# A change to a kernel

A Trainium2 kernel in raw Bass. Each change is traced through the code before it is run; then its result is given, and at the end why.

## The inputs

From the reference program:

~~~python
kernel_name = 'mk_audio_tower_d1_tok_audfeat256_r4_0cbbad'
~~~

The reference program's inputs, by name, type and shape:

~~~text
x: float32 [64, 1, 10240]
L0_tok_conv0_w: float32 [128, 1, 10]
L0_tok_conv0_b: float32 [128]
L0_tok_conv1_w: float32 [128, 128, 8]
L0_tok_conv1_b: float32 [128]
L0_tok_conv2_w: float32 [128, 128, 4]
L0_tok_conv2_b: float32 [128]
L0_tok_conv3_w: float32 [128, 128, 4]
L0_tok_conv3_b: float32 [128]
L0_tok_n0_w: float32 [128]
L0_tok_n0_b: float32 [128]
L0_tok_n1_w: float32 [128]
L0_tok_n1_b: float32 [128]
L0_tok_n2_w: float32 [128]
L0_tok_n2_b: float32 [128]
L0_tok_n3_w: float32 [128]
L0_tok_n3_b: float32 [128]
L0_tok_n4_w: float32 [128]
L0_tok_n4_b: float32 [128]
L0_tok_mlp_w1: float32 [128, 512]
L0_tok_mlp_b1: float32 [512]
L0_tok_mlp_w2: float32 [512, 512]
L0_tok_mlp_b2: float32 [512]
L0_tok_mlp_w3: float32 [512, 1]
L0_tok_mlp_b3: float32 [1]
L0_attn_wq: float32 [1024, 64]
L0_attn_wkv: float32 [128, 64]
L0_attn_wo: float32 [64, 1024]
L0_attn_q_norm_w: float32 [64]
L0_attn_k_norm_w: float32 [64]
L0_ffn_gamma: float32 [64]
L0_ffn_beta: float32 [64]
L0_ffn_Wr: float32 [64, 8]
L0_ffn_br: float32 [8]
L0_ffn_W1: float32 [8, 64, 128]
L0_ffn_b1: float32 [8, 128]
L0_ffn_W2: float32 [8, 128, 64]
L0_ffn_b2: float32 [8, 64]
~~~

## The kernel

This version passes the check below. Parts that the changes do not touch are left out, as marked.

~~~python
from contextlib import ExitStack, contextmanager
import numpy as np
import concourse.bass as bass
from concourse import mybir
F32 = mybir.dt.float32
BF16 = mybir.dt.bfloat16
F32R = mybir.dt.float32r
U32 = mybir.dt.uint32
ALU = mybir.AluOpType
ACT = mybir.ActivationFunctionType
AX_X = mybir.AxisListType.X
B = 64
L = 10240
C = 128
K0, ST0, PAD0 = 10, 5, 3
T0, T1, T2, T3 = 2048, 512, 256, 128
TN = T3 // 2
DMLP = 512
NH, DH = 16, 64
E, HID = 8, 128
# ... lines 21 to 23 left out
QUADS = B // 4
# ... lines 25 to 35 left out
PARAMS = ["b1", "b2", "b3", "g0", "g1", "g2", "g3", "g4", "e0", "e1", "e2", "e3", "e4"]
def offsets(table):
    at, out = 0, {}
    for name, n in table:
        out[name] = (at, n)
        at += n
    return out, at
# ... lines 43 to 49 left out
def audio_tower(nc, A, out):
    const_at, n_const = offsets(CONSTS)
    with ExitStack() as ctx:
        def sb(name, shape, dt=F32):
            return ctx.enter_context(nc.sbuf_tensor(name, shape, dt))
        def sem(name):
            return ctx.enter_context(nc.semaphore(name))
        ps = ctx.enter_context(nc.psum_tensor("ps", [128, 8, 512], F32))
        const = sb("const", [128, n_const])
        K = {name: const[:, a:a + n] for name, (a, n) in const_at.items()}
        par = sb("par", [128, len(PARAMS)])
        P_ = {name: par[:, n:n + 1] for n, name in enumerate(PARAMS)}
# ... lines 62 to 65 left out
        wo = sb("wo", [128, NH // 2, DH])
        qkw = sb("qkw", [128, 2 * DH])
        fcol = sb("fcol", [2 * DH, 2])
        fwr = sb("fwr", [2 * DH, E])
        fbr = sb("fbr", [128, E])
# ... lines 71 to 77 stand in the diff
        w123h, w123l = (sb(n, [128, 16, C], F32R) for n in ("w123h", "w123l"))
        onesr = sb("onesr", [128, 128], F32R)
        wmean = sb("wmean", [128, 16])
        w0mean = sb("w0mean", [GR, NG + 1])
        w0t = sb("w0t", [128, GR])
# ... lines 83 to 92 left out
        w0h, w0l = (raw.enter_context(nc.sbuf_tensor(n, [GR, NG, C], F32R)) for n in ("w0h", "w0l"))
        g0r = raw.enter_context(nc.sbuf_tensor("g0r", [GR, C], F32))
        w0 = raw.enter_context(nc.sbuf_tensor("w0", [GR, NG + 1, C], F32))
        w123 = raw.enter_context(nc.sbuf_tensor("w123", [128, 16, C], F32))
        ld_const = sem("ld_const")
        ld_conv = sem("ld_conv")
        ld_late = sem("ld_late")
        su_v = sem("su_v")
        su_p = sem("su_p")
        su_z = sem("su_z")
        ld_w0s = sem("ld_w0s")
        with nc.Block() as block:
            @block.sync
            def _(sp):
                sp.dma_start(const[:], A["const"]).then_inc(ld_const, 16)
                sp.dma_start(par[:], A["par"]).then_inc(ld_const, 16)
                sp.dma_start(w0[:], A["w0"]).then_inc(ld_const, 16)
                sp.dma_start(g0r[:], A["g0r"]).then_inc(ld_const, 16)
# ... lines 111 to 117 stand in the diff
                sp.wait_ge(su_z, 1)
                for j in range(TILES):
                    rows, groups = slice(j * SR, min((j + 1) * SR, GR)), slice(j * PER, min((j + 1) * PER, NG))
                    n = rows.stop - rows.start
                    for part, w in enumerate((w0h, w0h, w0l)):
                        sp.dma_start(w0s[part * SR:part * SR + n, groups, :].bitcast(F32), w[rows, groups, :].bitcast(F32)
                                     ).then_inc(ld_w0s, 16)
                sp.wait_ge(ld_w0s, 16 * 3 * TILES)
                sp.wait_ge(ld_late, 15 * 16)
            @block.gpsimd
            def _(po):
                po.memset(w0s[:].rearrange("p g c -> p (g c)").bitcast(F32), 0.0).then_inc(su_z, 1)
            @block.vector
            def _(ve):
                ve.memset(epsc[:, 0:1], EPS).then_inc(su_v, 1)
                ve.memset(epsc[:, 1:2], EPS_RMS).then_inc(su_v, 1)
                ve.wait_ge(ld_const, 64)
                ve.tensor_reduce(w0mean[:], w0[:], AX_X, ALU.add).then_inc(su_v, 1)
                ve.wait_ge(su_v, 3)
                ve.tensor_scalar(w0mean[:], w0mean[:], K["scaled"][0:GR, :], 1.0 / C, ALU.mult, ALU.mult
                                 ).then_inc(su_v, 1)
                ve.wait_ge(su_v, 4)
                ve.tensor_tensor(w0[:], w0[:], w0mean[:].unsqueeze(2).to_broadcast([GR, NG + 1, C]),
                                 ALU.subtract).then_inc(su_v, 1)
                ve.tensor_copy(identb[:], K["ident"]).then_inc(su_v, 1)
                ve.tensor_copy(maskb[:], K["mask"].unsqueeze(1).to_broadcast([128, 4, 128])).then_inc(su_v, 1)
# ... lines 144 to 146 left out
                ve.tensor_scalar(wmean[:], wmean[:], 1.0 / C, None, ALU.mult).then_inc(su_v, 1)
                ve.wait_ge(su_v, 9)
                ve.tensor_tensor(w123[:], w123[:], wmean[:].unsqueeze(2).to_broadcast([128, 16, C]),
                                 ALU.subtract).then_inc(su_v, 1)
                ve.wait_ge(su_p, 1)
                ve.tensor_copy(w0t[:], ps[:, 0, 0:GR]).then_inc(su_v, 1)
                ve.wait_ge(su_p, 2)
                ve.tensor_copy(bcen[:], ps[:, 1, 0:3]).then_inc(su_v, 1)
                ve.wait_ge(su_p, 3)
                ve.tensor_tensor(gram[:], ps[0:GR, 2, 0:GR], K["gmask"][0:GR, 0:GR], ALU.mult).then_inc(su_v, 1)
                ve.wait_ge(ld_late, 15 * 16)
                ve.scalar_tensor_tensor(out=wqk[:], in0=qkw[:, 0:DH], scalar=float(DH) ** -0.5,
                                        in1=qkw[:, DH:2 * DH], op0=ALU.mult, op1=ALU.mult).then_inc(su_v, 1)
                ve.tensor_tensor(w0[:, 0:NG, :], w0[:, 0:NG, :], g0r[:].unsqueeze(1).to_broadcast([GR, NG, C]), ALU.mult
                                 ).then_inc(su_v, 1)
                ve.wait_ge(su_v, 15)
                high, low = split(ve, w0h[:], w0l[:], w0[:, 0:NG, :])
                high().then_inc(su_v, 1)
                ve.wait_ge(su_v, 16)
                low().then_inc(su_v, 1)
                high, low = split(ve, w123h[:], w123l[:], w123[:])
# ... lines 168 to 170 left out
                ve.tensor_copy(onesr[:], K["ones"]).then_inc(su_v, 1)
                ve.wait_ge(su_v, 20)
            @block.tensor
            def _(pe):
                pe.wait_ge(ld_const, 64)
                pe.wait_ge(su_v, 5)
                pe.transpose(ps[:, 0, 0:GR], w0[:, NG, :], K["ident"][0:GR, 0:GR]).then_inc(su_p, 1)
                pe.matmul(ps[:, 1, 0:3], K["cmat"], par[:, 0:3], start=True, stop=True).then_inc(su_p, 1)
# ... lines 179 to 188 stand in the diff
            with ExitStack() as phase:
                def phase_sem(name):
                    handle = phase.enter_context(nc.semaphore(name))
                    numbers.append(handle.num)
                    return handle
# ... lines 194 to 198 left out
        with ExitStack() as tok:
            V["h3"] = tok.enter_context(nc.sbuf_tensor("h3", [128, B * T3], F32))
            with phase_semaphores() as phase_sem:
                conv_phase(nc, A, V, phase_sem)
            V["h4"] = tok.enter_context(nc.sbuf_tensor("h4", [128, B, TN], F32))
            with phase_semaphores() as phase_sem:
                importance_pool_phase(nc, V, phase_sem)
                attention_phase(nc, V, phase_sem)
            ffn_phase(nc, V, out, sem)
def conv_phase(nc, A, V, sem):
    ps, K, P_, epsc, bcen = V["ps"], V["K"], V["P"], V["epsc"], V["bcen"]
    w0s, w123h, w123l, onesr = (V[n] for n in ("w0s", "w123h", "w123l", "onesr"))
    gram, h3 = V["gram"], V["h3"]
    Y0, YA, YB, Y2, Y3, VB, XB = 0, 2, 3, 4, 5, 6, 7
    CHUNK = 2 * GC
    with ExitStack() as ctx:
        def sb(name, shape, dt=F32):
            return ctx.enter_context(nc.sbuf_tensor(name, shape, dt))
# ... lines 217 to 219 left out
        xs = gx
# ... lines 221 to 233 left out
        s_zero = sem("s_zero")
        ld_x = [sem("ld_x0"), sem("ld_x1")]
        st_x = [sem("st_x0"), sem("st_x1")]
        s_u, s_gx, s_v, s_ln0, s_r0, s_xs, s_xh, s_xl = (sem("s_" + n) for n in (
            "u", "gx", "v", "ln0", "r0", "xs", "xh", "xl"))
        s_c0, s_h0h, s_h0l = sem("s_c0"), sem("s_h0h"), sem("s_h0l")
        s_pad0 = [sem("s_pad0a"), sem("s_pad0b")]
        s_y = {s: sem("s_y" + s) for s in NORMS}
        s_sq = {s: sem("s_sq" + s) for s in NORMS}
        s_sqh = {s: sem("s_sqh" + s) for s in NORMS}
        s_sql = {s: sem("s_sql" + s) for s in NORMS}
        s_var = {s: sem("s_var" + s) for s in NORMS}
        s_ln = {s: sem("s_ln" + s) for s in NORMS}
        s_rs = {s: sem("s_rs" + s) for s in NORMS}
        s_yn = {s: sem("s_yn" + s) for s in NORMS}
        s_act = {s: sem("s_act" + s) for s in NORMS}
        s_hh = {s: sem("s_hh" + s) for s in ("1a", "1b", "2")}
        s_hl = {s: sem("s_hl" + s) for s in ("1a", "1b", "2")}
        s_pad1 = sem("s_pad1")
        s_pad2 = sem("s_pad2")
# ... lines 254 to 261 left out
        with nc.Block() as block:
            @block.sync
            def _(sp):
                def load(i):
                    if i >= 2:
                        sp.wait_ge(s_xs, i - 1)
                    sp.dma_start(x8[:, i % 2, :], A["x8"][i * GR:(i + 1) * GR, :]).then_inc(ld_x[i % 2], 16)
                def stack(i):
                    sp.wait_ge(s_xl, i + 1)
                    if i == 0:
                        sp.wait_ge(s_zero, 1)
                    if i >= 2:
                        sp.wait_ge(s_c0, 4 * (i - 1))
# ... lines 275 to 287 left out
            def _(pe):
# ... lines 289 to 315 left out
                def conv1(row, part):
                    s = "1" + "ab"[row]
                    def f(i):
# ... lines 319 to 322 left out
                        for t in range(4 * part, 4 * part + 4):
                            a, q = t // 4, t % 4
                            at = q * PH0 + a
# ... lines 326 to 330 left out
                def conv23(s, hh, hl, w_at, n_out, padded):
                    def f(i):
# ... lines 333 to 335 left out
                        for t in range(4):
                            at = (t % 2) * (n_out + 1) + t // 2
# ... lines 338 to 357 left out
            def _(ac):
# ... lines 359 to 379 left out
                def rsqrt(s):
                    def f(i):
                        ac.wait_ge(s_var[s], i + 1)
                        ac.activation(rs[s][:], ps[:, VB, 0:WIDTH[s]], ACT.Ln, bias=epsc[:, 0:1],
                                      scale=1.0 / (C - 1)).then_inc(s_ln[s], 1)
# ... lines 385 to 387 left out
                def rsqrt0(i):
# ... lines 389 to 391 left out
                    ac.activation(r0[:], ps[0:GR, XB, :], ACT.Ln, bias=K["eps0"][0:GR, :]).then_inc(s_ln0, 1)
# ... lines 393 to 400 left out
                def relu3(i):
                    ac.wait_ge(s_yn["3"], i + 1)
                    ac.activation(h3[:, i * 2 * T3:(i + 1) * 2 * T3], rs["3"][:], ACT.Relu, bias=P_["e3"],
                                  scale=P_["g3"]).then_inc(s_act["3"], 1)
# ... lines 405 to 410 left out
            def _(ve):
# ... lines 412 to 419 left out
                def scaled(i):
# ... lines 421 to 423 left out
                    ve.tensor_tensor(xs[:], x8[:, i % 2, :], r0[:], ALU.mult).then_inc(s_xs, 1)
# ... lines 425 to 514 left out
def importance_pool_phase(nc, V, sem):
    ps, K, P_, epsc = V["ps"], V["K"], V["P"], V["epsc"]
    h3, cs, h4, mv, rstd = V["h3"], V["cs"], V["h4"], V["mv"], V["rstd"]
    mw1, mw2, mcol = V["mw1"], V["mw2"], V["mcol"]
    NT = 4 * T3
    ZB, WB, IB, TB, PB = (0, 1), (2, 3), 4, 5, (6, 7)
    GROUPS = ((0, 4), (4, 7), (7, 10), (10, 13), (13, 16))
# ... lines 522 to 538 left out
    with ExitStack() as ctx:
        def sb(name, shape, dt=F32):
            return ctx.enter_context(nc.sbuf_tensor(name, shape, dt))
        w1h, w1l = (sb(n, [128, DMLP], F32R) for n in ("mw1h", "mw1l"))
# ... lines 543 to 562 left out
        S = {n: sem("m_" + n) for n in names}
        with nc.Block() as block:
            @block.tensor
            def _(pe):
# ... lines 567 to 571 left out
                def layer1(i, m):
# ... lines 573 to 577 left out
                    at = slice(m * 128, (m + 1) * 128)
                    three_passes(pe, ps[:, ZB[m % 2], :], w1h[:, at], w1l[:, at], xh[:, i % 2, :], xl[:, i % 2, :],
                                 True, True).then_inc(S["l1"], 1)
                def layer2(i, m):
# ... lines 582 to 586 left out
                    at = slice(m * 128, (m + 1) * 128)
# ... lines 588 to 613 left out
                def turn(i):
                    turn_bank_free()
                    for r in range(4):
                        at = (4 * i + r) * T3
# ... lines 618 to 620 left out
                def pool(i):
                    g, k = home[i]
                    if k == 0 and g >= 1:
                        pe.wait_ge(S["wx"], GROUPS[g][0])
# ... lines 625 to 628 left out
                    for r in range(4):
                        at = (2 * (k % 2) + r // 2) * C
# ... lines 631 to 633 left out
                def back(i):
# ... lines 635 to 638 left out
                    last.then_inc(S["xt"], 1)
# ... lines 640 to 660 left out
            def _(ac):
# ... lines 662 to 680 left out
                def rsqrt(g):
                    a, b = GROUPS[g]
                    at = slice(2 * a, 2 * b)
# ... lines 684 to 687 left out
                    ac.activation(pr[:, at], pl[:, at], ACT.Exp, scale=-0.5).then_inc(S["pr"], 1)
                def keep_turned(i):
# ... lines 690 to 692 left out
                    ac.activation(hT[:, i % 2, :], ps[:, TB, :], ACT.Copy).then_inc(S["hT"], 1)
                def relu(i):
                    ac.wait_ge(S["xt"], i + 1)
                    ac.activation(h4[:, 4 * i:4 * i + 4, :], ps[:, TB, 0:2 * C].rearrange("p (r n) -> p r n", r=4),
                                  ACT.Relu, bias=P_["e4"], scale=P_["g4"]).then_inc(S["h4"], 1)
# ... lines 698 to 716 left out
                ac.wait_ge(S["mv"], QUADS)
                ac.activation(lrs[:], mv[:, :, 1], ACT.Ln, bias=epsc[:, 0:1]).then_inc(S["all"], 1)
# ... lines 719 to 722 left out
            def _(ve):
# ... lines 724 to 751 left out
                def sigmoid(g):
                    at = slice(4 * GROUPS[g][0], 4 * GROUPS[g][1])
                    ve.wait_ge(S["ex"], g + 1)
                    ve.tensor_scalar(ex[:, at], ex[:, at], 1.0, None, ALU.add).then_inc(S["imp"], 1)
                    ve.wait_ge(S["imp"], 5 * g + 1)
                    ve.reciprocal(impn[:, at], ex[:, at]).then_inc(S["imp"], 1)
                    ve.wait_ge(S["imp"], 5 * g + 2)
                    ve.tensor_scalar(imp[:, at], impn[:, at], EPS, None, ALU.add).then_inc(S["imp"], 1)
                def share(g):
                    a, b = GROUPS[g]
                    at = slice(4 * a, 4 * b)
                    ve.wait_ge(S["tot"], g + 1)
                    ve.reciprocal(rtot[:, at], ps[:, IB, B:B + 4 * (b - a)]).then_inc(S["imp"], 1)
# ... lines 765 to 773 left out
                def stats(i):
# ... lines 775 to 778 left out
                    for n in range(2):
                        at = (2 * (k % 2) + n) * C
# ... lines 781 to 786 left out
                def whiten(i):
                    g, k = home[i]
                    ve.wait_ge(S["pr"], g + 1)
                    if i >= 2:
                        ve.wait_ge(S["xt"], i - 1)
                    for n in range(2):
                        at, p = (2 * (k % 2) + n) * C, 2 * i + n
# ... lines 794 to 860 left out
def attention_phase(nc, V, sem):
    ps, K, epsc = V["ps"], V["K"], V["epsc"]
    h4, mv, rstd = V["h4"], V["mv"], V["rstd"]
    wqkv, wo, wqk, identb, maskb = V["wqkv"], V["wo"], V["wqk"], V["identb"], V["maskb"]
    T, QK, HH = C, NH * DH, NH // 2
    NT = 4 * T
    half = DH // 2
    SB, QB, QT, TB, OB, XB = (0, 1), (3, 4), 2, 5, 6, 7
# ... lines 869 to 894 left out
    with ExitStack() as ctx:
        def sb(name, shape, dt=F32):
            return ctx.enter_context(nc.sbuf_tensor(name, shape, dt))
# ... lines 898 to 927 left out
        yt = sb("ayt", [T, 4, DH])
# ... lines 929 to 933 left out
        S = {n: sem("a_" + n) for n in names}
        with nc.Block() as block:
            @block.tensor
            def _(pe):
# ... lines 938 to 942 left out
                def x_t(q):
# ... lines 944 to 948 left out
                    last.then_inc(S["xt"], 1)
                    readers.append(("xa", q + 1))
                def k_v(q):
                    x_bank_free()
                    pe.wait_ge(S["xa"], q + 1)
# ... lines 954 to 968 left out
                def project(m):
# ... lines 970 to 972 left out
                    if i % 4 == 0:
                        pe.wait_ge(S["xa"], i // 4 + 1)
# ... lines 975 to 1039 left out
                pe.wait_ge(S["set"], 3)
# ... lines 1041 to 1062 left out
            def _(ve):
# ... lines 1064 to 1116 left out
                def residual(q):
# ... lines 1118 to 1122 left out
                    ve.tensor_tensor(yt[:], turned[:, :, 0, :], h, ALU.add).then_inc(S["yt"], 1)
                    ve.wait_ge(S["yt"], q + 1)
                    ve.tensor_tensor(h, turned[:, :, 1, :], yt[:], ALU.add).then_inc(S["res"], 1)
# ... lines 1126 to 1136 left out
                ve.memset(kT[:], 0.0).then_inc(S["set"], 1)
                high, low = split(ve, wh[:], wl[:], wqkv[:])
                high().then_inc(S["set"], 1)
                ve.wait_ge(S["set"], 2)
                low().then_inc(S["set"], 1)
                ve.wait_ge(S["set"], 3)
# ... lines 1143 to 1163 left out
            def _(ac):
                def keep_x(q):
                    ac.wait_ge(S["xt"], q + 1)
# ... lines 1167 to 1169 left out
                    ac.activation(xT[:, q % 2, :], ps[:, XB, :], ACT.Copy).then_inc(S["xa"], 1)
                def rms_k(q):
                    ac.wait_ge(S["kss"], q + 1)
                    ac.activation(kln[:], kss[:], ACT.Ln, bias=epsc[:, 1:2], scale=1.0 / DH).then_inc(S["kln"], 1)
# ... lines 1174 to 1202 left out
                def keep_q(m):
# ... lines 1204 to 1207 left out
                    ac.activation(qT[:, i % 2, 4 * h:4 * h + 4, :], ps[:, QT, :].rearrange("p (h t) -> p h t", h=4),
                                  ACT.Copy).then_inc(S["qT"], 1)
                def exps(n):
# ... lines 1211 to 1215 left out
                    for h in range(4):
                        head = 4 * k + h
                        last = ac.activation(pb[:, i % 2, head, :], ps[:, SB[n % 2], h * T:(h + 1) * T], ACT.Exp,
                                             bias=mx[:, k, h:h + 1], accum_out=sm[:, i % 2, head:head + 1])
                    last.then_inc(S["ex"], 1)
                def keep_o(m):
# ... lines 1222 to 1225 left out
                    ac.activation(oT[:, i // 4 % 2, 4 * h:4 * h + 4, i % 4, :],
                                  ps[:, OB, :].rearrange("p (h t) -> p h t", h=4), ACT.Copy).then_inc(S["oT"], 1)
                def keep_y(q):
# ... lines 1229 to 1231 left out
                    ac.activation(ysb[:], ps[:, XB, :], ACT.Copy).then_inc(S["y"], 1)
# ... lines 1233 to 1252 left out
                ac.wait_ge(S["mv"], QUADS)
                ac.activation(lrs[:], mv[:, :, 1], ACT.Ln, bias=epsc[:, 0:1]).then_inc(S["all"], 1)
# ... lines 1255 to 1258 left out
            def _(po):
                def normal_x(q, n):
                    items = slice(4 * q, 4 * q + 4)
                    if n == 0:
                        if q >= 1:
                            po.wait_ge(S["xp"], 3 * q - 1)
                        po.tensor_tensor(xc[:], h4[:, items, :], mv[:, items, 0].unsqueeze(2).to_broadcast([T, 4, DH]),
                                         ALU.subtract).then_inc(S["xp"], 1)
                    elif n == 1:
                        po.wait_ge(S["xp"], 3 * q + 1)
                        if q >= 1:
                            po.wait_ge(S["xn"], q)
                        po.tensor_tensor(xf[:], xc[:], rstd[:, items].unsqueeze(2).to_broadcast([T, 4, DH]), ALU.mult
                                         ).then_inc(S["xp"], 1)
                    high, low = split(po, xn[:, q % 2, :, 0, :], xn[:, q % 2, :, 1, :], xf[:])
                    if n == 2:
                        po.wait_ge(S["xp"], 3 * q + 2)
                        if q >= 2:
                            po.wait_ge(S["xt"], q - 1)
                        high().then_inc(S["xp"], 1)
                    elif n == 3:
                        po.wait_ge(S["xp"], 3 * q + 3)
# ... lines 1281 to 1336 left out
                    if u in at_kmul:
                        scale_k(at_kmul[u])
                    if u in at_kn:
                        weigh_k(at_kn[u])
# ... lines 1341 to 1354 stand in the diff
        w1s = sb("fw1s", [2 * DH, E, HID])
        w1h, w1l = (sb(n, [2 * DH, E, HID], F32R) for n in ("fw1h", "fw1l"))
        wrs = sb("fwrs", [2 * DH, E])
        wr2 = sb("fwr2", [2 * DH, 2 * E], F32R)
# ... lines 1359 to 1365 stand in the diff
        rt = sb("frt", [T, B])
# ... lines 1367 to 1373 stand in the diff
        eq = sb("feq", [T, GI, E])
        tg = sb("ftg", [T, GI, E])
        m1, m2, i1, i2, df, th = (sb("f" + n, [T, GI]) for n in ("m1", "m2", "i1", "i2", "df", "th"))
        hot = sb("fhot", [T, 2, GI, E])
        w12 = sb("fw12", [T, 2, GI])
# ... lines 1379 to 1397 stand in the diff
                copied = {"xa": 0, "gc": 0}
                def bank_a_free():
                    for name, n in copied.items():
                        if n:
                            pe.wait_ge(S[name], n)
                def prep(q):
                    bank_a_free()
                    pe.wait_ge(S["xs"], q + 1)
                    for r in range(4):
                        last = pe.transpose(ps[:, AB, r * T:(r + 1) * T],
                                            xs[:, q % 2, r, :, :].rearrange("p a d -> p (a d)").bitcast(F32), K["ident"])
                    last.then_inc(S["xt"], 1)
                    copied["xa"] += 1
                def logits(q):
                    pe.wait_ge(S["xa"], q + 1)
                    if q >= 4:
# ... lines 1414 to 1420 stand in the diff
                    bank_a_free()
                    pe.wait_ge(S["wts"], q // 4 + 1)
                    for r in range(4):
                        last = pe.transpose(ps[:, AB, r * T:(r + 1) * T],
                                            gst[:, 4 * (q % 4) + r, :, :].rearrange("p a e -> p (a e)").bitcast(F32),
                                            K["ident"])
                    last.then_inc(S["gt"], 1)
                    copied["gc"] += 1
                def up(q, e):
# ... lines 1430 to 1452 stand in the diff
                        e = 2 * p + odd
                        last = pe.matmul(ps[DH * odd:DH * odd + DH, YB, :], fw2[:, e, :], hw[:, e % 4, :],
                                         start=False, stop=(p == NP - 1), skip_group_check=True)
                    last.then_inc(S["down"], 1)
                def turn(q):
                    pe.wait_ge(S["yc"], q + 1)
                    if q >= 1:
                        pe.wait_ge(S["fin"], q)
                    for r in range(4):
                        last = pe.transpose(ps[:, TB, r * T:(r + 1) * T], ysb[:, q % 2, r * T:(r + 1) * T], K["ident"])
                    last.then_inc(S["ft"], 1)
                for e in range(E):
# ... lines 1465 to 1488 stand in the diff
                        turn(q - 1)
                down(QUADS - 1, NP - 1)
                turn(QUADS - 1)
            @block.scalar
# ... lines 1493 to 1510 stand in the diff
                    if q >= 2:
                        ac.wait_ge(S["ft"], q - 1)
                    ac.activation(ysb[:, q % 2, :], ps[:, YB, :], ACT.Copy).then_inc(S["yc"], 1)
                def tanh(g):
                    ac.wait_ge(S["df"], g + 1)
                    ac.activation(th[:], df[:], ACT.Tanh, scale=0.5).then_inc(S["th"], 1)
                ac.preload_act_table_set("natural_log_exp_and_others")
                ac.wait_ge(S["r"], 2)
                ac.activation(rr[:], rt[:], ACT.Ln, bias=epsc[:, 0:1]).then_inc(S["r"], 1)
                ac.wait_ge(S["r"], 3)
                ac.activation(rr[:], rr[:], ACT.Exp, scale=-0.5).then_inc(S["r"], 1)
                ac.preload_act_table_set("gelu_and_others")
                for q in range(4):
# ... lines 1524 to 1529 stand in the diff
                        keep_x(prep_t[s - 1])
                    if s - 1 in gate_t:
                        keep_gates(gate_t[s - 1])
                    if s in gating and gating[s][1] == 4:
                        tanh(gating[s][0])
                    gelu(q, 2 * p)
                    if p == 1 and q >= 1:
                        keep_y(q - 1)
                    gelu(q, 2 * p + 1)
                keep_y(QUADS - 1)
            @block.vector
            def _(ve):
                chain = [0]
                def step(instruction):
                    chain[0] += 1
                    return instruction.then_inc(S["gch"], 1)
                def settled():
                    ve.wait_ge(S["gch"], chain[0])
                riota = K["riota"].unsqueeze(1).to_broadcast([T, GI, E])
                def wide(x):
                    return x[:].unsqueeze(2).to_broadcast([T, GI, E])
                def gate_part(g, n):
                    if n == 0:
                        ve.wait_ge(S["lg"], 4 * (g + 1))
                        pair = ps[:, LB, 0:GI * 2 * E].rearrange("p (i e) -> p i e", i=GI)
# ... lines 1555 to 1557 left out
                        ve.tensor_tensor(lg[:], pair[:, :, E:2 * E], lga[:], ALU.add).then_inc(S["lr"], 1)
                        ve.wait_ge(S["lr"], g + 1)
                    elif n == 1:
                        step(ve.tensor_reduce(m1[:], lg[:], AX_X, ALU.max))
                        settled()
                        step(ve.tensor_tensor(eq[:], lg[:], wide(m1), ALU.is_equal))
# ... lines 1564 to 1566 left out
                    elif n == 2:
# ... lines 1568 to 1571 left out
                        step(ve.scalar_tensor_tensor(out=l2[:], in0=hot[:, 0, :, :], scalar=-3.0e38, in1=lg[:],
                                                     op0=ALU.mult, op1=ALU.add))
                        settled()
                    elif n == 3:
                        step(ve.tensor_reduce(m2[:], l2[:], AX_X, ALU.max))
                        settled()
                        if g >= 1:
                            ve.wait_ge(S["th"], g)
                        ve.tensor_tensor(df[:], m1[:], m2[:], ALU.subtract).then_inc(S["df"], 1)
# ... lines 1581 to 1589 left out
                    elif n == 5:
                        ve.wait_ge(S["th"], g + 1)
                        ve.tensor_scalar(w12[:, 0, :], th[:], 0.5, 0.5, ALU.mult, ALU.add)
                        step(ve.tensor_scalar(w12[:, 1, :], th[:], -0.5, 0.5, ALU.mult, ALU.add))
# ... lines 1594 to 1596 left out
                    else:
                        step(ve.tensor_tensor(wf[:], hot[:, 0, :, :], hot[:, 1, :, :], ALU.add))
                        settled()
                        if g >= 1:
                            ve.wait_ge(S["gt"], 4 * g)
# ... lines 1602 to 1607 stand in the diff
                        low().then_inc(S["wts"], 1)
# ... lines 1609 to 1618 stand in the diff
                    turned = ps[:, TB, :].rearrange("p (r a d) -> p r a d", r=4, a=2)
                    ve.tensor_tensor(yt[:], turned[:, :, 0, :], h4[:, 4 * q:4 * q + 4, :], ALU.add).then_inc(S["yt"], 1)
                    ve.wait_ge(S["yt"], q + 1)
                    if q >= 2:
                        ve.wait_ge(stored[q % 2], 16 * (q // 2))
                    ve.tensor_tensor(yo[:, q % 2, :, :], turned[:, :, 1, :], yt[:], ALU.add).then_inc(S["fin"], 1)
                ve.tensor_copy(betab[:], fcol[0:DH, 1:2].to_broadcast([DH, T])).then_inc(S["set"], 1)
                ve.tensor_tensor(rt[:], rstd[:], rstd[:], ALU.mult).then_inc(S["r"], 1)
                ve.wait_ge(S["r"], 1)
# ... lines 1628 to 1634 stand in the diff
                rhigh, rlow = split(ve, wr2[:, 0:E], wr2[:, E:2 * E], wrs[:])
# ... lines 1636 to 1648 stand in the diff
                ve.tensor_tensor(rr[:], rr[:], rstd[:], ALU.mult).then_inc(S["r"], 1)
                ve.wait_ge(S["sp"], 1)
                ve.tensor_tensor(b1p[:], ps[:, AB, 0:E], fb1[:], ALU.add)
                ve.tensor_tensor(brp[:], ps[:, LB, 0:E], fbr[:], ALU.add).then_inc(S["set"], 1)
                for n in range(7):
                    gate_part(0, n)
                for s in range(SLOTS):
                    q, p = s // NP, s % NP
                    mult(q, 2 * p)
                    if s in gating:
                        gate_part(*gating[s])
# ... lines 1660 to 1662 left out
                finish(QUADS - 1)
            @block.gpsimd
            def _(po):
                po.memset(gst[:].rearrange("t i a e -> t (i a e)").bitcast(F32), 0.0).then_inc(S["gz"], 1)
                po.wait_ge(S["r"], 5)
                for q in range(QUADS):
                    if q >= 2:
                        po.wait_ge(S["xt"], q - 1)
                    if q >= 1:
                        po.wait_ge(S["xs"], q)
                    items = slice(4 * q, 4 * q + 4)
                    po.tensor_tensor(xc[:], h4[:, items, :], mv[:, items, 0].unsqueeze(2).to_broadcast([T, 4, DH]),
                                     ALU.subtract).then_inc(S["xp"], 1)
                    po.wait_ge(S["xp"], 3 * q + 1)
                    po.tensor_tensor(xn[:], xc[:], rr[:, items].unsqueeze(2).to_broadcast([T, 4, DH]), ALU.mult
                                     ).then_inc(S["xp"], 1)
                    po.wait_ge(S["xp"], 3 * q + 2)
                    high, low = split(po, xs[:, q % 2, :, 0, :], xs[:, q % 2, :, 1, :], xn[:])
                    high().then_inc(S["xp"], 1)
                    po.wait_ge(S["xp"], 3 * q + 3)
# ... lines 1683 to 1689 stand in the diff
                    sp.wait_ge(s, 16 * (QUADS // 2))
def shape_constants():
    i, j = np.arange(128)[:, None], np.arange(128)[None, :]
    same = (i // KR == j // KR) & (i < GR) & (j < GR) & (i % KR <= K0) & (j % KR <= K0)
    freqs = (np.float32(10000.0) ** (np.float32(-2.0) * np.arange(DH // 2, dtype=np.float32) / np.float32(DH)))
    theta = np.arange(128, dtype=np.float32)[:, None] * freqs.astype(np.float32)[None, :]
    cos, sin = np.cos(theta), np.sin(theta)
    cols = {"ident": i == j, "cmat": (i == j) - 1.0 / C,
            "gmask": same / (C - 1.0), "blkones": same, "tri": i <= j, "stri": i < j,
            "ones": np.ones((128, 128)), "mask": np.where(j <= i, 0.0, -1e30),
            "iota": np.broadcast_to(np.arange(TN), (128, TN)),
            "ropec": np.concatenate([cos, cos], 1), "ropes": np.concatenate([-sin, sin], 1),
            "eps0": np.where(i % KR <= K0, EPS, 1.0), "scaled": (i % KR <= K0) * 1.0,
            "riota": np.broadcast_to(E - np.arange(E), (128, E))}
    return np.concatenate([np.asarray(cols[n], np.float32) for n, _ in CONSTS], 1)
def patch_index():
    g, k, c = np.arange(NG)[:, None, None], np.arange(K0)[None, :, None], np.arange(GC)[None, None, :]
# ... lines 1707 to 1709 left out
    s = np.abs(s)
    return np.where(s >= L, 2 * (L - 1) - s, s)
def kernel(**inputs):
    import concourse.bacc as _bacc
    from concourse.bass_utils import run_bass_kernel_spmd as _run
    a = {n.replace("L0_", ""): np.asarray(v) for n, v in inputs.items()}
    x = a["x"].reshape(B, L)
    x8 = np.ones((PAIRS, NG, KR, 2, GC), np.float32)
    x8[:, :, 0:K0] = x[:, patch_index()].reshape(PAIRS, 2, NG, K0, GC).transpose(0, 2, 3, 1, 4)
    f0 = np.concatenate([a["tok_conv0_w"].reshape(C, K0).T, a["tok_conv0_b"].reshape(1, C), a["tok_n0_b"].reshape(1, C)],
                        0)
    w0 = np.zeros((NG, KR, NG + 1, C), np.float32)
# ... lines 1722 to 1725 left out
    par = np.stack([a[f"tok_conv{n}_b"] for n in (1, 2, 3)] + [a[f"tok_n{n}_w"] for n in range(5)]
                   + [a[f"tok_n{n}_b"] for n in range(5)], 1)
    mcol = np.concatenate([a["tok_mlp_b1"].reshape(4, 128).T, a["tok_mlp_b2"].reshape(4, 128).T,
                           a["tok_mlp_w3"].reshape(4, 128).T,
                           np.broadcast_to(a["tok_mlp_b3"].reshape(1, 1), (128, 1))], 1)
# ... lines 1731 to 1737 stand in the diff
        "par": par,
        "w0": w0.reshape(GR, NG + 1, C),
        "g0r": np.tile(np.concatenate([np.broadcast_to(a["tok_n0_w"], (K0 + 1, C)), np.ones((1, C), np.float32)], 0),
                       (NG, 1)),
        "w123": np.concatenate(taps, 1),
# ... lines 1743 to 1745 left out
        "wqkv": np.concatenate([np.concatenate([wq.T, wkv[0:DH][halves].T, wkv[DH:].T], 1)] * 2, 0),
        "wo": a["attn_wo"].T.reshape(NH // 2, 2 * DH, DH).transpose(1, 0, 2),
        "qkw": np.broadcast_to(np.concatenate([a["attn_q_norm_w"][halves], a["attn_k_norm_w"][halves]]), (128, 2 * DH)),
        "fcol": np.tile(np.stack([a["ffn_gamma"], a["ffn_beta"]], 1), (2, 1)),
        "fwr": np.tile(a["ffn_Wr"], (2, 1)),
        "fbr": np.broadcast_to(a["ffn_br"], (128, E)),
# ... lines 1752 to 1758 stand in the diff
    nc = _bacc.Bacc("TRN2", target_bir_lowering=False, num_devices=1)
    A = {}
    for name in list(arrays):
# ... lines 1762 to 1767 stand in the diff
    return r.results[0]["out"]
~~~

## The check

Each version is built for the chip and then run in the instruction-level simulator with its race detector on. The run must end, and the outputs must be finite and agree with the reference within bounds. A version can fail by a data race, a semaphore race, a deadlock, NaN or inf, wrong values, a read of memory that it has not written, or a refusal by the build. The simulator fills memory that was never written with NaN and refuses most reads of bytes that still belong to an earlier tile.

## Change 1, to the kernel above

~~~diff
--- before.py
+++ after.py
@@ -71,7 +71,6 @@
         fw1 = sb("fw1", [2 * DH, E, HID])
         fb1 = sb("fb1", [HID, E])
         fw2 = sb("fw2", [HID, E, DH])
-        fsel = sb("fsel", [128, E, HID])
         fb2 = sb("fb2", [128, 2 * DH])
         fmask = sb("fmask", [128, 2])
         w0s = sb("w0s", [3 * SR, NG, C], F32R)
@@ -111,7 +110,7 @@
                 sp.dma_start(w123[:], A["w123"]).then_inc(ld_conv, 16)
                 for dst, name in ((mw1, "mw1"), (mw2, "mw2"), (mcol, "mcol"), (wqkv, "wqkv"), (wo, "wo"),
                                   (qkw, "qkw"), (fcol, "fcol"), (fwr, "fwr"), (fbr, "fbr"), (fw1, "fw1"),
-                                  (fb1, "fb1"), (fw2, "fw2"), (fsel, "fsel"), (fb2, "fb2"),
+                                  (fb1, "fb1"), (fw2, "fw2"), (fb2, "fb2"),
                                   (fmask, "fmask")):
                     sp.dma_start(dst[:], A[name]).then_inc(ld_late, 16)
                 sp.wait_ge(su_v, 17)
@@ -179,10 +178,10 @@
                 pe.wait_ge(su_v, 11)
                 pe.matmul(ps[0:GR, 2, 0:GR], w0t[:], w0t[:], start=True, stop=True).then_inc(su_p, 1)
         raw.close()
-        V = dict(ps=ps, K=K, P=P_, w0s=w0s, w123h=w123h, w123l=w123l, onesr=onesr,
+        V = dict(gates=A["gates"], ps=ps, K=K, P=P_, w0s=w0s, w123h=w123h, w123l=w123l, onesr=onesr,
                  gram=gram, bcen=bcen, epsc=epsc, mw1=mw1, mw2=mw2, mcol=mcol,
                  cs=cs, mv=mv, rstd=rstd, wqkv=wqkv, wo=wo, wqk=wqk, identb=identb, maskb=maskb, fcol=fcol, fwr=fwr,
-                 fbr=fbr, fw1=fw1, fb1=fb1, fw2=fw2, fsel=fsel, fb2=fb2, fmask=fmask)
+                 fbr=fbr, fw1=fw1, fb1=fb1, fw2=fw2, fb2=fb2, fmask=fmask)
         @contextmanager
         def phase_semaphores():
             numbers = []
@@ -1341,14 +1340,15 @@
 def ffn_phase(nc, V, out, sem):
     ps, K, epsc = V["ps"], V["K"], V["epsc"]
     h4, mv, rstd = V["h4"], V["mv"], V["rstd"]
-    fcol, fwr, fbr, fw1, fb1, fw2, fsel, fb2, fmask = (V[n] for n in (
-        "fcol", "fwr", "fbr", "fw1", "fb1", "fw2", "fsel", "fb2", "fmask"))
+    fcol, fwr, fbr, fw1, fb1, fw2, fb2, fmask = (V[n] for n in (
+        "fcol", "fwr", "fbr", "fw1", "fb1", "fw2", "fb2", "fmask"))
     T, NT = C, 4 * C
     NP = E // 2
     SLOTS = NP * QUADS
     GI = 16
     GROUPS = B // GI
-    U, G, YB, AB, LB, TB = (0, 1), (2, 3), 4, 5, 6, 7
+    U, YB, AB, LB, TB = (0, 1, 2, 3), 4, 5, 6, 7
+    GROW = 4 * E
     with ExitStack() as ctx:
         def sb(name, shape, dt=F32):
             return ctx.enter_context(nc.sbuf_tensor(name, shape, dt))
@@ -1359,7 +1359,6 @@
         betab = sb("fbetab", [DH, T])
         b1p = sb("fb1p", [HID, E])
         brp = sb("fbrp", [T, E])
-        selr = sb("fselr", [128, E, HID], F32R)
         b2h, b2l, bst = (sb(n, [128, 2 * DH], F32R) for n in ("fb2h", "fb2l", "fbst"))
         b2m = sb("fb2m", [128, 2 * DH])
         rr = sb("frr", [T, B])
@@ -1367,7 +1366,7 @@
         xc = sb("fxc", [T, 4, DH])
         xn = sb("fxn", [T, 4, DH])
         xs = sb("fxs", [T, 2, 4, 2, DH], F32R)
-        xa = sb("fxa", [2 * DH, QUADS, NT], F32R)
+        xa = sb("fxa", [2 * DH, 8, NT], F32R)
         lga = sb("flga", [T, GI, E])
         lg = sb("flg", [T, GI, E])
         l2 = sb("fl2", [T, GI, E])
@@ -1379,19 +1378,23 @@
         wf = sb("fwf", [T, GI, E])
         gst = sb("fgst", [T, GI, 16, E], F32R)
         gT = sb("fgT", [128, 2, NT], F32R)
+        gF = sb("fgF", [64, 2, NT])
+        gb = V["h3"][:].rearrange("p (b e t) -> p b e t", b=2, e=E)
         hg = sb("fhg", [HID, 4, NT])
         hw = sb("fhw", [HID, 4, NT])
         ysb = sb("fysb", [2 * DH, 2, NT])
         yt = sb("fyt", [T, 4, DH])
         yo = sb("fyo", [T, 2, 4, DH])
-        names = ("set", "sp", "r", "xp", "xs", "xt", "xa", "lg", "lr", "gch", "df", "th", "wts", "gt", "gc", "up",
-                 "gelu", "gate", "mult", "gz", "down", "yc", "ft", "fin", "yt")
+        names = ("set", "sp", "r", "xp", "xs", "xt", "xa", "lg", "lr", "gch", "df", "th", "wts", "gt", "gc", "gf", "up",
+                 "gelu", "mult", "gz", "down", "yc", "ft", "fin", "yt")
         S = {n: sem("f_" + n) for n in names}
         stored = [sem("stored0"), sem("stored1")]
+        kept = sem("f_kept")
+        spread = [sem("f_spread0"), sem("f_spread1")]
         out_v = out.rearrange("b t d -> t b d")
-        prep_t = {16 * (g - 1) + s: 4 * g + k for g in range(1, GROUPS) for k, s in enumerate((0, 1, 3, 4))}
-        gate_t = {4 * q - 2: q for q in range(1, QUADS)}
-        gating = {16 * (g - 1) + 7 + n: (g, n) for g in range(1, GROUPS) for n in range(7)}
+        prep_t = {16 * (g - 1) + k: 4 * g + k for g in range(1, GROUPS) for k in range(4)}
+        gate_t = {4 * q - 5: q for q in range(2, QUADS)}
+        gating = {16 * (g - 1) + 4 + n: (g, n) for g in range(1, GROUPS) for n in range(7)}
         with nc.Block() as block:
             @block.tensor
             def _(pe):
@@ -1414,7 +1417,7 @@
                         pe.wait_ge(S["lr"], q // 4)
                     for r in range(4):
                         at = (4 * (q % 4) + r) * 2 * E
-                        last = pe.matmul(ps[:, LB, at:at + 2 * E], xa[:, q, r * T:(r + 1) * T], wr2[:], start=True,
+                        last = pe.matmul(ps[:, LB, at:at + 2 * E], xa[:, q % 8, r * T:(r + 1) * T], wr2[:], start=True,
                                          stop=True, skip_group_check=True)
                     last.then_inc(S["lg"], 1)
                 def gates(q):
@@ -1430,23 +1433,16 @@
                     i = E * q + e
                     if e == 0:
                         pe.wait_ge(S["xa"], q + 1)
-                    if i >= 2:
-                        pe.wait_ge(S["gelu"], i - 1)
-                    pe.matmul(ps[:, U[e % 2], :], w1h[:, e, :], xa[:, q, :], start=True, stop=False)
-                    pe.matmul(ps[:, U[e % 2], :], w1l[:, e, :], xa[:, q, :], start=False, stop=True
+                    if i >= 4:
+                        pe.wait_ge(S["gelu"], i - 3)
+                    pe.matmul(ps[:, U[e % 4], :], w1h[:, e, :], xa[:, q % 8, :], start=True, stop=False)
+                    pe.matmul(ps[:, U[e % 4], :], w1l[:, e, :], xa[:, q % 8, :], start=False, stop=True
                               ).then_inc(S["up"], 1)
-                def gate(q, e):
-                    i = E * q + e
-                    if e == 0:
-                        pe.wait_ge(S["gc"], q + 1)
-                    if i >= 2:
-                        pe.wait_ge(S["mult"], i - 1)
-                    pe.matmul(ps[:, G[e % 2], :], selr[:, e, :], gT[:, q % 2, :], start=True, stop=True
-                              ).then_inc(S["gate"], 1)
                 def down(q, p):
                     if p == 0:
                         if q >= 1:
                             pe.wait_ge(S["yc"], q)
+                        pe.wait_ge(S["gc"], q + 1)
                         pe.matmul(ps[:, YB, :], bst[:], gT[:, q % 2, :], start=True, stop=False, skip_group_check=True)
                     pe.wait_ge(S["mult"], E * q + 2 * p + 2)
                     for odd in range(2):
@@ -1465,24 +1461,24 @@
                     pe.matmul(ps[:, AB, e:e + 1], fw1[0:DH, e, :], fcol[0:DH, 1:2], start=True, stop=True)
                 pe.wait_ge(S["set"], 1)
                 pe.matmul(ps[:, LB, 0:E], betab[:], fwr[0:DH, :], start=True, stop=True).then_inc(S["sp"], 1)
-                pe.wait_ge(S["set"], 9)
+                pe.wait_ge(S["set"], 8)
                 for q in range(4):
                     prep(q)
                     if q >= 1:
                         logits(q - 1)
                 logits(3)
                 gates(0)
+                gates(1)
                 for s in range(SLOTS):
                     q, p = s // NP, s % NP
                     for e in (2 * p, 2 * p + 1):
                         up(q, e)
-                        gate(q, e)
                     if s >= 1:
                         down((s - 1) // NP, (s - 1) % NP)
                     if s in prep_t:
                         prep(prep_t[s])
-                    if s - 2 in prep_t:
-                        logits(prep_t[s - 2])
+                    if s - 1 in prep_t:
+                        logits(prep_t[s - 1])
                     if s in gate_t:
                         gates(gate_t[s])
                     if p == 1 and q >= 1:
@@ -1493,18 +1489,24 @@
             def _(ac):
                 def keep_x(q):
                     ac.wait_ge(S["xt"], q + 1)
-                    ac.activation(xa[:, q, :], ps[:, AB, :], ACT.Copy).then_inc(S["xa"], 1)
+                    if q >= 8:
+                        ac.wait_ge(S["up"], E * (q - 7))
+                        ac.wait_ge(S["lg"], q - 7)
+                    ac.activation(xa[:, q % 8, :], ps[:, AB, :], ACT.Copy).then_inc(S["xa"], 1)
                 def keep_gates(q):
                     ac.wait_ge(S["gt"], q + 1)
                     if q >= 2:
-                        ac.wait_ge(S["down"], NP * (q - 1))
+                        ac.wait_ge(kept, 16 * (q - 1))
+                    ac.activation(gF[GROW:GROW + E, q % 2, :], ps[GROW:GROW + E, AB, :], ACT.Copy).then_inc(S["gf"], 1)
+                    if q >= 2:
+                        ac.wait_ge(S["down"], NP * (q - 2) + 1)
                     ac.activation(gT[:, q % 2, :], ps[:, AB, :], ACT.Copy).then_inc(S["gc"], 1)
                 def gelu(q, e):
                     i = E * q + e
                     ac.wait_ge(S["up"], i + 1)
                     if i >= 4:
                         ac.wait_ge(S["mult"], i - 3)
-                    ac.activation(hg[:, e % 4, :], ps[:, U[e % 2], :], ACT.Gelu, bias=b1p[:, e:e + 1]
+                    ac.activation(hg[:, e % 4, :], ps[:, U[e % 4], :], ACT.Gelu, bias=b1p[:, e:e + 1]
                                   ).then_inc(S["gelu"], 1)
                 def keep_y(q):
                     ac.wait_ge(S["down"], NP * (q + 1))
@@ -1524,6 +1526,7 @@
                     keep_x(q)
                 tanh(0)
                 keep_gates(0)
+                keep_gates(1)
                 for s in range(SLOTS):
                     q, p = s // NP, s % NP
                     if s - 1 in prep_t:
@@ -1602,6 +1605,7 @@
                         else:
                             ve.wait_ge(S["gz"], 1)
                         twice = wf[:].unsqueeze(2).to_broadcast([T, GI, 2, E])
+                        ve.tensor_copy(gst[:, :, 4, :].bitcast(F32), wf[:])
                         high, low = split(ve, gst[:, :, 0:4:2, :], gst[:, :, 1:4:2, :], twice)
                         step(high())
                         settled()
@@ -1609,10 +1613,11 @@
                 def mult(q, e):
                     i = E * q + e
                     ve.wait_ge(S["gelu"], i + 1)
-                    ve.wait_ge(S["gate"], i + 1)
+                    if e == 0:
+                        ve.wait_ge(spread[q % 2], 16 * (q // 2 + 1))
                     if i >= 4:
                         ve.wait_ge(S["down"], (i - 4) // 2 + 1)
-                    ve.tensor_tensor(hw[:, e % 4, :], ps[:, G[e % 2], :], hg[:, e % 4, :], ALU.mult
+                    ve.tensor_tensor(hw[:, e % 4, :], gb[:, q % 2, e, :], hg[:, e % 4, :], ALU.mult
                                      ).then_inc(S["mult"], 1)
                 def finish(q):
                     ve.wait_ge(S["ft"], q + 1)
@@ -1628,7 +1633,6 @@
                 ve.tensor_tensor(rt[:], rt[:], mv[:, :, 1], ALU.mult).then_inc(S["r"], 1)
                 ve.tensor_scalar(w1s[:], fw1[:], fcol[:, 0:1], None, ALU.mult).then_inc(S["set"], 1)
                 ve.tensor_scalar(wrs[:], fwr[:], fcol[:, 0:1], None, ALU.mult).then_inc(S["set"], 1)
-                ve.tensor_copy(selr[:], fsel[:]).then_inc(S["set"], 1)
                 ve.wait_ge(S["set"], 3)
                 high, low = split(ve, w1h[:], w1l[:], w1s[:])
                 high()
@@ -1636,13 +1640,13 @@
                 rhigh()
                 bhigh, blow = split(ve, b2h[:], b2l[:], fb2[:])
                 bhigh().then_inc(S["set"], 1)
-                ve.wait_ge(S["set"], 5)
+                ve.wait_ge(S["set"], 4)
                 blow().then_inc(S["set"], 1)
                 low()
                 rlow()
+                ve.wait_ge(S["set"], 5)
+                ve.tensor_scalar(b2m[:], b2l[:].bitcast(F32), fmask[:, 1:2], None, ALU.mult).then_inc(S["set"], 1)
                 ve.wait_ge(S["set"], 6)
-                ve.tensor_scalar(b2m[:], b2l[:].bitcast(F32), fmask[:, 1:2], None, ALU.mult).then_inc(S["set"], 1)
-                ve.wait_ge(S["set"], 7)
                 ve.scalar_tensor_tensor(out=bst[:], in0=b2h[:].bitcast(F32), scalar=fmask[:, 0:1], in1=b2m[:],
                                         op0=ALU.mult, op1=ALU.add).then_inc(S["set"], 1)
                 ve.wait_ge(S["r"], 4)
@@ -1683,7 +1687,19 @@
                     low().then_inc(S["xs"], 1)
             @block.sync
             def _(sp):
+                def spread_gates(q):
+                    sp.wait_ge(S["gf"], q + 1)
+                    sp.dma_start(V["gates"][q], gF[GROW:GROW + E, q % 2, :]).then_inc(kept, 16)
+                    sp.wait_ge(kept, 16 * (q + 1))
+                    if q >= 2:
+                        sp.wait_ge(S["mult"], E * (q - 1))
+                    sp.dma_start(gb[:, q % 2, :, :], V["gates"][q].partition_broadcast(HID)
+                                 ).then_inc(spread[q % 2], 16)
+                spread_gates(0)
+                spread_gates(1)
                 for q in range(QUADS):
+                    if q + 2 < QUADS:
+                        spread_gates(q + 2)
                     sp.wait_ge(S["fin"], q + 1)
                     sp.dma_start(out_v[:, 4 * q:4 * q + 4, :], yo[:, q % 2, :, :]).then_inc(stored[q % 2], 16)
                 for s in stored:
@@ -1731,7 +1747,7 @@
     halves = np.concatenate([np.arange(0, DH, 2), np.arange(1, DH, 2)])
     wq = a["attn_wq"].reshape(NH, DH, DH)[:, halves].reshape(NH * DH, DH)
     wkv = a["attn_wkv"]
-    k, e, m = np.arange(128)[:, None, None], np.arange(E)[None, :, None], np.arange(HID)[None, None, :]
+    k = np.arange(128)[:, None, None]
     arrays = {
         "x8": x8.reshape(PAIRS * GR, 2 * GC),
         "const": shape_constants(),
@@ -1752,7 +1768,6 @@
         "fw1": np.tile(a["ffn_W1"].transpose(1, 0, 2), (2, 1, 1)),
         "fb1": a["ffn_b1"].T,
         "fw2": a["ffn_W2"].transpose(1, 0, 2),
-        "fsel": np.asarray((k % E == e) & (k < 2 * E) & (m >= 0), np.float32),
         "fb2": np.concatenate([np.tile(a["ffn_b2"], (16, 1)), np.zeros((128, DH), np.float32)], 1),
         "fmask": np.asarray(np.concatenate([k[:, :, 0] < 2 * E, (k[:, :, 0] >= 2 * E) & (k[:, :, 0] < 4 * E)], 1), np.float32),
     }
@@ -1762,6 +1777,7 @@
         v = np.ascontiguousarray(arrays.pop(name))
         arrays[f"in_{name}"] = v
         A[name] = nc.dram_tensor(f"in_{name}", v.shape, F32, kind="ExternalInput").ap()
+    A["gates"] = nc.dram_tensor("gates", (QUADS, E, 4 * C), F32, kind="Internal").ap()
     out = nc.dram_tensor("out", (B, C, TN), F32, kind="ExternalOutput").ap()
     audio_tower(nc, A, out)
     r = _run(nc, [arrays], core_ids=[0])
~~~

### Trace

1. The hunks, in the diff's order.
- Setup: the SBUF tensor `fsel` is removed.
- Setup, sync queue: `(fsel, "fsel")` leaves the list of loads that increment `ld_late`.
- `V` gains `gates` and loses `fsel`.
- `ffn_phase` head: `U` becomes banks 0 to 3, `G` goes, `GROW = 32`.
- `selr` is removed.
- `xa` shrinks from `QUADS` = 16 slots to 8.
- New `gF` [64, 2, 512], `gb` as a view of `h3`, semaphores `gf`, `kept`, `spread`; `gate` goes; new tables `prep_t`, `gate_t`, `gating`.
- `logits` reads `xa[:, q % 8]`.
- `up` uses `U[e % 4]` and waits `gelu >= i - 3`; `gate` is removed; `down` waits on `gc`.
- PE main body: `set` wait 9 becomes 8, `gates(1)` is added, `logits` moves to `s - 1`.
- ACT: `keep_x` gains waits, `keep_gates` gains a copy into `gF`, `gelu` reads `U[e % 4]`.
- ACT: `keep_gates(1)` is added.
- DVE: a copy into `gst[:, :, 4, :]`.
- DVE `mult` waits on `spread` and reads `gb`.
- DVE: the `selr` copy goes, and the `set` waits drop by one.
- SP: `spread_gates`, two DMAs through DRAM `gates`.
- Host: the `fsel` array goes, and the DRAM tensor `gates` (16, 8, 512) is declared.

2. The semaphore `ld_late` comes first in program order. The old list holds mw1, mw2, mcol, wqkv, wo, qkw, fcol, fwr, fbr, fw1, fb1, fw2, fsel, fb2, fmask: 15 entries. Each does `.then_inc(ld_late, 16)`, so the total is 240, which agrees with the constant `15 * 16` of the passing code.

3. The new list holds mw1, mw2, mcol, wqkv, wo (5), qkw, fcol, fwr, fbr, fw1 (10), fb1, fw2, fb2, fmask (14). The total is 14 × 16 = 224.

4. Do the waits follow the new count? The printed, unchanged lines are `sp.wait_ge(ld_late, 15 * 16)` at the end of the sync body and `ve.wait_ge(ld_late, 15 * 16)` in the vector body. No hunk touches either line. Does another instruction add the missing 16? The other DMAs of the block increment `ld_const`, `ld_conv` and `ld_w0s`. In the old version the 15 loads alone made exactly 240, and the diff adds no increment of `ld_late`. The Trainium skill, page "DMA: Bandwidth & Descriptors", states that a DMA's increment sums to 16 once all its engines finish, so 14 loads give no more than 224. The value 240 is never reached.

5. Who stops, and where? DVE makes its `su_v` increments up to the `gram` product. That is 5 at the `w0` subtraction (PE waits 5), 9 at the `wmean` scale, 10 at the `w123` subtraction, 11 at `w0t` (PE waits 11), 12 at `bcen` and 13 at `gram`. It then blocks at `ve.wait_ge(ld_late, 240)` with `su_v` = 13. SP issues the 14 loads and blocks at `sp.wait_ge(su_v, 17)`, since increments 14 to 17 lie behind the DVE wait. PE finishes its three setup instructions and POOL its memset. The setup block never ends, on any schedule.

6. Can the build refuse before the run? SBUF use falls: `fsel` and `selr` free 4 KiB each per partition, `xa` frees 8 × 2 KiB, and `gF` adds 2 × 512 × 4 = 4 KiB. The view `gb` splits 64 × 128 = 8192 columns into 2 × 8 × 512, matching `hg[:, e % 4, :]`. The ACT copy reads PSUM partitions 32 to 39 and writes SBUF partitions 32 to 39 in fp32, inside the 64 partitions of `gF`. Both new DMAs touch only SBUF and DRAM, fp32 to fp32, so there is no cast on the SP queue. The broadcast has 128 outermost and repeats only the source, which the same DMA page permits. In `mult` both inputs are SBUF from partition 0. The copy into `gst[:, :, 4, :].bitcast(F32)` writes plain fp32 into a tensor that `gT` carries on to an F32R matmul; whether the builder checks this is not shown by the printed lines.

7. The `set` count after the change, for completeness: `betab` 1, `w1s` 2, `wrs` 3, `bhigh` 4, `blow` 5, `b2m` 6, `bst` 7, `brp` 8. The waits 3, 4, 5, 6 and PE's 8 each match their producer.

8. Banks `U`. `up` with i = 4 writes bank 0 after `gelu >= 1`, the read of i = 0. At i = 127 it writes bank 3 after `gelu >= 124`, the read of i = 123. Since 8 is a multiple of 4, `e % 4` equals `i % 4`, and the reuse is ordered.

9. Slots of `xa`. `keep_x(8)` overwrites slot 0 after `up >= 8` and `lg >= 1`, the readers of quad 0. `keep_x(15)` overwrites slot 7 after `up >= 64` and `lg >= 8`. `prep(15)` stands at s = 35, and `up` reached 64 at s = 31, so the wait can be met.

10. The gates path. `gst[:, :, 4, :]` becomes row 4 × 8 = 32 to 39 after the transpose, which is `GROW`. The new copy follows `settled()` on `wf` and the wait on `gt` or `gz`. It has no increment of its own and precedes `step(high())` and `low().then_inc(S["wts"], 1)` on the in-order DVE queue. `bst` is a sum of terms masked by `fmask`, which is zero from row 32, so the new rows add nothing to the bias matmul. `gF` slot `q % 2` is rewritten after `kept >= 16 * (q - 1)`. SP waits on `kept` after each store, so one DMA is in flight on it. `gb` slot 0 is rewritten for q = 2 after `mult >= 8`, and `mult(2, 0)` waits `spread[0] >= 32`. Whether `attention_phase` still uses `h3` lies in lines left out; it ends before this block.

11. The new schedule. `gates(2)` at s = 3 comes after `down(0, 0)` at s = 1, and `keep_gates(2)` waits `down >= 1`, the only remaining reader of `gT` slot 0. For g = 1, `logits(7)` runs at s = 4, gating parts run at s = 4 to 10, and `gates(4)` at s = 11 waits `wts >= 2`, given at s = 10. Part 6 waits `gt >= 4`, and `gates(3)` ran at s = 7. On SP, `spread_gates(2)` needs `mult >= 8` before the store of quad 0, and `finish(0)` comes later, so no cycle shows here.

12. Weighing. The `ffn_phase` changes close on the printed lines, apart from the open point on the fp32 write into `gst` in step 6. The stale constant in steps 3 to 5 is certain on every schedule and lies in the first block, before any of that code runs. The forecast is a hang: DVE waits for `ld_late` to reach 240 while it stops at 224, and SP waits on `su_v >= 17` behind it.

Verdict before the run: it deadlocks (chance of passing: 2 in 100).

### Result

The version deadlocked.

~~~text
DeadlockException: Deadlock detected!
simulate(): machine quiescent with 12 timeline(s) still parked — deadlock:
  Core 0: DVE is stuck at I-112 (TensorScalarPtr, kernel.py:157): ld_late (Sem102) is 224 and must be >= 240. Everything found on this core that adds to it has run; SP I-70 (DMACopy, kernel.py:115) is the last in program order.
  Core 0: ACT is stuck at I-136 (EventSemaphore, just before kernel.py:358): barrier_Pool_Activation_PE_DVE_SP_release (Sem97) is 0 and must be >= 1. PL I-145 (EventSemaphore, just before kernel.py:511) would add 4, but comes 1 instruction after I-144, where PL is stuck; 6 more instructions would add to it.
  Core 0: PL is stuck at I-144 (EventSemaphore, just before kernel.py:511): barrier_Pool_Activation_PE_DVE_SP_gather (Sem96) is 2 and must be >= 4. ACT I-9251 (Drain, jus
~~~

## Trying a fix

Step 4 found it. The message holds DVE at `kernel.py:157` with `ld_late` at 224 and 240 required: 14 × 16 against the stale `15 * 16`. The last adder is the sync queue's load at `kernel.py:115`. Both printed waits need 14, since SP's final one is equally stale.

~~~diff
--- before.py
+++ after.py
@@ -123,5 +123,5 @@
                                      ).then_inc(ld_w0s, 16)
                 sp.wait_ge(ld_w0s, 16 * 3 * TILES)
-                sp.wait_ge(ld_late, 15 * 16)
+                sp.wait_ge(ld_late, 14 * 16)
             @block.gpsimd
             def _(po):
@@ -154,5 +154,5 @@
                 ve.wait_ge(su_p, 3)
                 ve.tensor_tensor(gram[:], ps[0:GR, 2, 0:GR], K["gmask"][0:GR, 0:GR], ALU.mult).then_inc(su_v, 1)
-                ve.wait_ge(ld_late, 15 * 16)
+                ve.wait_ge(ld_late, 14 * 16)
                 ve.scalar_tensor_tensor(out=wqk[:], in0=qkw[:, 0:DH], scalar=float(DH) ** -0.5,
                                         in1=qkw[:, DH:2 * DH], op0=ALU.mult, op1=ALU.mult).then_inc(su_v, 1)
~~~

Both waits now ask for 224, the full sum of the 14 loads, so neither can pass before every load has landed and both can be met. The patch changes no space total and no other count. The risk is what the hang hid: the new `ffn_phase` schedule, `gb` over `h3`, and the fp32 copy into `gst`. On the printed lines their waits are ordered and meetable, so a pass is likely. Chance of passing: 89 in 100.

The patched version passed the check.

The run confirms that the stale `15 * 16` was the only fault the check could find, and that the `ffn_phase` changes which the hang hid pass it too; the patched version was not run on a chip. The patch cures the fault: both waits ask for the full sum of the 14 loads. It gives up no overlap and no part of the change. The SP constant was corrected in the same run, so no run tested that line alone.

## Why change 1 failed

A wait's constant must not exceed the sum of the increments that can reach it; this comes from the code. Before the change, the `fsel` load supplied 16 of the 240, so both hand-written constants were exact. The Trainium skill, page "DMA: Bandwidth & Descriptors", states that the full increment means the data has landed, so the full sum for the 14 loads is also enough. A chip would hang as well (not run), because nothing adds the missing 16.

The trace in hindsight. Steps 3 and 4 decided it, and step 5 placed the stop on DVE correctly. The trace named no second fault. The patched version changes only the two constants, so its pass settles, for the check alone, step 6's doubt on the fp32 copy into `gst[:, :, 4, :]` and supports steps 7 to 11. Step 10 rested on left-out lines for the use of `h3` in `attention_phase`, and step 5's count from 5 to 9 crossed left-out lines.

To carry over. When a change removes an entry from a list of DMAs that share one completion semaphore, recount the entries and compare 16 times the count with every hand-written wait on that semaphore, including waits that the diff does not touch.
